# A change to a kernel

A Trainium2 kernel in Tile for eight cores. Each change is traced through the code before it is run; then its result is given, and at the end why.

## The inputs

From the reference program:

~~~python
kernel_name = 'mk_hybrid_d1_jaxref_r8_34913c'
~~~

The reference program's inputs, by name, type and shape, before any split over the cores:

~~~text
L0_attn_a_x: bfloat16 [16, 256, 128]
L0_attn_a_rms_w: bfloat16 [128]
L0_attn_a_in_W: bfloat16 [128, 512]
L0_attn_a_in_b: bfloat16 [512]
L0_attn_a_conv_w: bfloat16 [256, 4]
L0_attn_a_conv_b: bfloat16 [256]
L0_attn_a_A_log: bfloat16 [256, 16]
L0_attn_a_dbc_W: bfloat16 [256, 48]
L0_attn_a_dbc_b: bfloat16 [48]
L0_attn_a_dup_W: bfloat16 [16, 256]
L0_attn_a_dup_b: bfloat16 [256]
L0_attn_a_out_W: bfloat16 [256, 128]
L0_attn_a_out_b: bfloat16 [128]
L0_attn_b_W_in: bfloat16 [512, 128]
L0_attn_b_b_in: bfloat16 [512]
L0_attn_b_W_out: bfloat16 [128, 128]
L0_attn_b_b_out: bfloat16 [128]
L0_ffn_gate_w: bfloat16 [16, 128]
L0_ffn_expert_bias: bfloat16 [16]
L0_ffn_w_gate: bfloat16 [16, 128, 128]
L0_ffn_w_up: bfloat16 [16, 128, 128]
L0_ffn_w_down: bfloat16 [16, 128, 128]
L0_ffn_shared_gate_w: bfloat16 [128, 128]
L0_ffn_shared_up_w: bfloat16 [128, 128]
L0_ffn_shared_down_w: bfloat16 [128, 128]
~~~

## The kernel

This version passes the check below. Parts that the changes do not touch are left out, as marked.

~~~python
import numpy as np
import ml_dtypes
import concourse.bass as bass
from concourse import mybir
BF = mybir.dt.bfloat16
F32 = mybir.dt.float32
HF = mybir.dt.float16
ALU = mybir.AluOpType
# ... lines 9 to 14 stand in the diff
    nc = tc.nc
    V, S, G, T, Q = nc.vector, nc.scalar, nc.gpsimd, nc.tensor, nc.sync
    bf = ml_dtypes.bfloat16
    NB, NT, E = 2, 256, 16
    x_in = ins["L0_attn_a_x"]
    out = outs[0]
    ident_d = nc.inline_tensor(np.eye(128, dtype=np.float32).astype(bf), name="ident_c")
    cst = tc.sbuf_pool(name="cst", bufs=1)
    wk = tc.sbuf_pool(name="wk", bufs=2)
    one = tc.sbuf_pool(name="one", bufs=1)
    pw = tc.psum_pool(name="pw", bufs=6)
    pa = tc.psum_pool(name="pa", bufs=2)
    with cst as cst, wk as wk, one as one, pw as pw, pa as pa, \
            tc.manual_schedule(engines={ET.Activation, ET.SP, ET.DVE, ET.Pool, ET.PE}), \
            nc.allow_low_precision("bf16 operands, fp32 accumulation"), \
            nc.allow_non_contiguous_dma(reason="small parameter loads"):
        x0s = []
        for b in range(NB):
            x0 = cst.tile([128, 2, 128], BF, name=f"x0_{b}")
            Q.dma_start(out=x0[:], in_=x_in[b, :, :].rearrange("(p c) d -> p c d", c=2))
            x0s.append(x0)
        ident = cst.tile([128, 128], BF, name="ident")
        S.dma_start(out=ident[:], in_=ident_d[:, :])
        inW = cst.tile([128, 512], BF, name="inW")
        S.dma_start(out=inW[:], in_=ins["L0_attn_a_in_W"][:, :])
        cwb = wk.tile([128, 256, 4], BF, name="cwb", tag="hc", bufs=4)
        S.dma_start(out=cwb[:], in_=ins["L0_attn_a_conv_w"][:, :].unsqueeze(0).to_broadcast([128, 256, 4]))
        def col(name, key, n):
            t = cst.tile([128, n], BF, name=name)
            Q.dma_start(out=t[:], in_=ins[key][:].rearrange("(n p) -> p n", p=128))
# ... lines 45 to 48 left out
        cwn_b = cst.tile([128, 2, 4], BF, name="cwn_b")
        Q.dma_start(out=cwn_b[:], in_=ins["L0_attn_a_conv_w"][:, :].rearrange("(h p) k -> p h k", p=128))
        dbcW = cst.tile([128, 2, 49], BF, name="dbcW")
        V.memset(dbcW[:], 0.0)
        dsrc = ins["L0_attn_a_dbc_W"][:, :].rearrange("(h p) n -> p h n", p=128)
        S.dma_start(out=dbcW[:, :, 0:16], in_=dsrc[:, :, 0:16])
        S.dma_start(out=dbcW[:, :, 17:49], in_=dsrc[:, :, 16:48])
        dbcb = cst.tile([49, 1], BF, name="dbcb")
        V.memset(dbcb[:], 1.0)
        Q.dma_start(out=dbcb[0:16, :], in_=ins["L0_attn_a_dbc_b"][0:16].rearrange("(n o) -> n o", o=1))
        Q.dma_start(out=dbcb[17:49, :], in_=ins["L0_attn_a_dbc_b"][16:48].rearrange("(n o) -> n o", o=1))
        dupW = cst.tile([17, 256], BF, name="dupW")
        S.dma_start(out=dupW[0:16, :], in_=ins["L0_attn_a_dup_W"][:, :])
        S.dma_start(out=dupW[16:17, :], in_=ins["L0_attn_a_dup_b"][:].rearrange("(o n) -> o n", o=1))
        alog = cst.tile([128, 2, 16], BF, name="alog")
        Q.dma_start(out=alog[:], in_=ins["L0_attn_a_A_log"][:, :].rearrange("(h p) n -> p h n", p=128))
        def bcrow(name, key, n, eng=Q):
            t = cst.tile([128, n], BF, name=name)
            eng.dma_start(out=t[:], in_=ins[key][:].unsqueeze(0).to_broadcast([128, n]))
            return t
        outb = bcrow("outb", "L0_attn_a_out_b", 128, S)
        outW = cst.tile([128, 2, 128], BF, name="outW")
        mhalf = cst.tile([128, 4], F32, name="mhalf")
        G.memset(mhalf[:], -0.5)
        ones1 = cst.tile([1, 128], BF, name="ones1")
        identh = cst.tile([128, 128], HF, name="identh")
        rmsw = cst.tile([128, 1], F32, name="rmsw")
        Wc = cst.tile([128, 4, 256], HF, name="Wc")
# ... lines 77 to 79 left out
        x1b = cst.tile([128, 2], F32, name="x1b")
        dbcbf = cst.tile([49, 1], F32, name="dbcbf")
        negA = cst.tile([128, 2, 16], F32, name="negA")
        WT = {nm: cst.tile([128, 17, 128], BF, name=nm + "_T") for nm in ("w_gate", "w_up", "w_down")}
        WinT = cst.tile([128, 512], BF, name="WinT")
        WoT = cst.tile([128, 128], BF, name="WoT")
        gwT = cst.tile([128, 16], BF, name="gwT")
        eb2 = cst.tile([128, 16], F32, name="eb2")
        bin_r = cst.tile([1, 512], BF, name="bin_r")
        late = {}
        def late_loads():
            Q.dma_start(out=outW[:], in_=ins["L0_attn_a_out_W"][:, :].rearrange("(h p) n -> p h n", p=128))
            late["ebias"] = bcrow("ebias", "L0_ffn_expert_bias", 16)
            late["bout"] = bcrow("bout", "L0_attn_b_b_out", 128)
            Q.dma_start(out=bin_r[:], in_=ins["L0_attn_b_b_in"][:].rearrange("(o n) -> o n", o=1))
            Q.dma_start_transpose(out=gwT[:], in_=ins["L0_ffn_gate_w"][:, :])
            for nm in ("w_gate", "w_up", "w_down"):
                Q.dma_start_transpose(out=WT[nm][:, 16, :], in_=ins["L0_ffn_shared_" + nm[2:] + "_w"][:, :])
                Q.dma_start_transpose(out=WT[nm][:, 0:16, :].rearrange("d e i -> d (e i)"),
                                      in_=ins["L0_ffn_" + nm][:, :, :].rearrange("e i d -> (e i) d"))
            Q.dma_start_transpose(out=WinT[:], in_=ins["L0_attn_b_W_in"][:, :])
            Q.dma_start_transpose(out=WoT[:], in_=ins["L0_attn_b_W_out"][:, :])
        AF_ = cst.tile([128, 2, 2 * 16 * 32 + 2], BF, name="AQK")
# ... lines 103 to 129 stand in the diff
            G.memset(AQ[:, :, :, 10:12], 1.0)
            G.memset(AK[:, :, :, 8:10], 0.25)
            for b in range(NB):
                G.memset(Vgs[b][:], 1.0)
        def ln_stats(x, nm, rows):
            st = wk.tile([128, 2, 6], F32, name="st" + nm)
            mv = wk.tile([128, 2, 2], F32, name="mv" + nm)
            for c in range(2):
                V.bn_stats(out=st[:, c, :], in_=x[:, c, :])
            for c in range(2):
                V.bn_aggr(out=mv[:, c, :], in_=st[:, c, :])
            n = len(rows)
            ve = wk.tile([128, 2, n], F32, name="ve" + nm)
            for i, (mu, ad) in enumerate(rows):
                V.tensor_scalar(out=ve[:, :, i:i + 1], in0=mv[:, :, 1:2], scalar1=mu, scalar2=ad, op0=ALU.mult, op1=ALU.add)
            rs = wk.tile([128, 2, n], F32, name="rs" + nm)
            G.tensor_tensor(out=rs[:].rearrange("p c n -> p (c n)"), in0=ve[:].rearrange("p c n -> p (c n)"),
                            in1=mhalf[:, 0:2 * n], op=ALU.pow)
            return mv, rs
        def normed(x, mv, rs, i, nm, dt=HF):
            t = wk.tile([128, 2, 128], dt, name=nm, bufs=1 if dt == F32 else 2)
            eng = G if dt == F32 else V
            for c in range(2):
                eng.tensor_scalar(out=t[:, c, :], in0=x[:, c, :], scalar1=mv[:, c, 0:1], scalar2=rs[:, c, i:i + 1],
                                op0=ALU.subtract, op1=ALU.mult)
            return t
        def transp2(src, nm):
            ps = pw.tile([128, 2, 128], HF, name="tps" + nm, tag="w")
            for c in range(2):
                T.transpose(out=ps[:, c, :], in_=src[:, c, :], identity=identh[:])
            return ps
        def pre_stats(b):
            x0 = x0s[b]
            e1, e2 = 1e-5, 1e-6
            mv, rs = ln_stats(x0, "A", [(1.0, e1), (1.0 + e2, e1 * e2)])
            hT = wk.tile([128, 3 + NT], HF, name="hT")
            V.memset(hT[:, 0:3], 0.0)
            return dict(b=b, x0=x0, mv=mv, rs=rs, hT=hT)
        def pre_h(m):
            h = normed(m["x0"], m["mv"], m["rs"], 1, "hA")
            m["tp"] = transp2(h, "A")
        def pre_hT(m):
            V.tensor_scalar(out=m["hT"][:, 3:].rearrange("m (p c) -> m c p", c=2), in0=m["tp"][:], scalar1=rmsw[:], scalar2=None, op0=ALU.mult)
# ... lines 173 to 198 left out
        def pre_dbc(m):
            b, x1 = m["b"], m["x1"]
            pd = pw.tile([49, NT], F32, name="pd", tag="w")
            for hf in range(2):
                T.matmul(out=pd[:], lhsT=dbcW[:, hf, :], rhs=x1[:, hf, :], start=(hf == 0), stop=(hf == 1))
            dbc = wk.tile([49, NT], HF, name="dbcT")
            V.tensor_scalar(out=dbc[:], in0=pd[:], scalar1=dbcbf[:], scalar2=None, op0=ALU.add)
            bcd = nc.dram_tensor(f"bcd{b}", [32, NT], HF)
            Q.dma_start(out=bcd[:, :], in_=dbc[17:49, :])
            m["BC"] = BC = []
            for i in range(2):
                t = wk.tile([128, 16, NT], HF, name=f"bc{i}", tag="bc", bufs=4)
                for z in range(0, 16, 4):
                    Q.dma_start(out=t[:, z:z + 4, :], in_=bcd[16 * i + z:16 * i + z + 4, :].unsqueeze(0).to_broadcast([128, 4, NT]))
                BC.append(t)
            pu = m["pu"] = pw.tile([128, 2, NT], F32, name="pu", tag="w")
            for hf in range(2):
                T.matmul(out=pu[:, hf, :], lhsT=dupW[:, 128 * hf:128 * hf + 128], rhs=dbc[0:17, :], start=True, stop=True)
        def pre_g(m):
            pg = pw.tile([128, 2, NT], F32, name="pg", tag="w")
            for hf in range(2):
                T.matmul(out=pg[:, hf, :], lhsT=inW[:, 256 + 128 * hf:384 + 128 * hf], rhs=m["hT"][:, 3:], start=True, stop=True)
            sg = m["sg"] = wk.tile([128, 2, NT], HF, name="sgT")
            for hf in range(2):
                S.activation(out=sg[:, hf, :], in_=pg[:, hf, :], func=AF.Silu, bias=inb[:, 2 + hf:3 + hf])
        def pre_base(m):
            base = m["base"] = wk.tile([128, 2, 128], F32, name="baseA", tag="base", bufs=3)
            xn = normed(m["x0"], m["mv"], m["rs"], 0, "xnA", F32)
            G.tensor_tensor(out=base[:], in0=xn[:], in1=m["x0"][:], op=ALU.add)
            G.tensor_tensor(out=base[:], in0=base[:], in1=outb[:].unsqueeze(1).to_broadcast([128, 2, 128]), op=ALU.add)
        def sp_abs(m):
            m["ab"] = ab = wk.tile([128, 2, NT], F32, name="ab", tag="sq", bufs=1)
            for hf in range(2):
                S.activation(out=ab[:, hf], in_=m["pu"][:, hf], func=AF.Abs)
        def sp_log(m):
            ab = m["ab"]
            for hf in range(2):
                S.activation(out=ab[:, hf], in_=ab[:, hf], func=AF.Exp, scale=-1.0)
            for hf in range(2):
                S.activation(out=ab[:, hf], in_=ab[:, hf], func=AF.Ln, bias=1.0)
        def sp_dl(m):
            pu, ab = m["pu"], m["ab"]
            m["dl"] = dl = pw.tile([128, 2, NT], F32, name="dl", tag="w")
            m["dx"] = dx = wk.tile([128, 2, NT], HF, name="dx")
            for hf in range(2):
# ... lines 244 to 333 stand in the diff
            rep = wk.tile([128, 2, 16], F32, name="rep")
            V.tensor_scalar(out=sc[:], in0=sc[:], scalar1=1.0, scalar2=1e-9, op0=ALU.add, op1=ALU.max)
            for c in range(2):
                V.max(out=m8[:, c, :], in_=sel[:, c, :])
            for c in range(2):
                V.match_replace(out=rep[:, c, :], in_to_replace=m8[:, c, :], in_values=sel[:, c, :], imm_value=-3e38)
            V.scalar_tensor_tensor(out=sc[:], in0=rep[:], scalar=-1e38, in1=sc[:], op0=ALU.is_lt, op1=ALU.mult)
            sm = wk.tile([128, 2], F32, name="sm")
            V.reduce_sum(out=sm[:], in_=sc[:], axis=AX)
            V.reciprocal(out=sm[:], in_=sm[:])
            cb = wk.tile([128, 2, 16], HF, name="cb")
            V.scalar_tensor_tensor(out=cb[:], in0=sc[:], scalar=2.826, in1=sm[:].unsqueeze(2).to_broadcast([128, 2, 16]),
                                   op0=ALU.mult, op1=ALU.mult)
# ... lines 347 to 422 stand in the diff
            s2 = wk.tile([128, 2, 32], F32, name="s2")
            V.reduce_sum(out=s2[:], in_=sq[:], axis=AX)
# ... lines 425 to 430 stand in the diff
                for g in range(4):
                    for c in range(2):
# ... lines 433 to 503 stand in the diff
            gr = wk.tile([128, 2, 16, 8], F32, name="gr", bufs=1)
            V.tensor_tensor(out=gr[:], in0=Gt[:], in1=rd[:].unsqueeze(3).to_broadcast([128, 2, 16, 8]), op=ALU.mult)
            O = wk.tile([128, 2, 16, 8], HF, name="O")
            V.tensor_tensor(out=O[:], in0=pav[:, :, :, 0:8], in1=gr[:], op=ALU.mult)
# ... lines 508 to 523 stand in the diff
                (recv,) = cc.sems
                cc.remote_dma_broadcast_einops(every[:], x[:].rearrange("p c d -> p (c d)"), remote_sem=recv, repeat="R p f -> S p R f")
# ... lines 526 to 532 stand in the diff
        V.tensor_copy(out=identh[:], in_=ident[:])
        V.tensor_copy(out=rmsw[:], in_=rmsw_b[:])
        pre_h(m0)
        wc(0)
        wc(1)
        pre_hT(m0)
        wc(2)
        wc(3)
        pre_px(m0, 0)
        pre_px(m0, 1)
        cg = consts()
        next(cg)
        pre_h(m1)
        next(cg)
        next(cg)
        pre_hT(m1)
        for _ in cg:
            pass
        pre_x1(m0)
        pre_g(m0)
        pre_px(m1, 0)
        pre_dbc(m0)
        pre_px(m1, 1)
# ... lines 556 to 615 stand in the diff
~~~

## The check

Each version is built for the chip and then run in the instruction-level simulator with its race detector on. The run must end, and the outputs must be finite and agree with the reference within bounds. A version can fail by a data race, a semaphore race, a deadlock, NaN or inf, wrong values, a read of memory that it has not written, or a refusal by the build. The simulator fills memory that was never written with NaN and refuses most reads of bytes that still belong to an earlier tile. Tile gives a tile its slot at its first write; tiles of one tag take their slots in the order in which the code first writes them, while other ready work may be reordered; a deadlock over slots is found when the kernel is built.

## Change 1, to the kernel above

~~~diff
--- before.py
+++ after.py
@@ -9,6 +9,7 @@
 AF = mybir.ActivationFunctionType
 AX = mybir.AxisListType.X
 ET = mybir.EngineType
+SILU, LNEXP, SQRT = "silu_and_others", "natural_log_exp_and_others", "sqrt_and_others"
 def input_shard_spec():
     return {"L0_attn_a_x": (("core_a", "core_b", "hbm"), None, None)}
 def kernel(tc, ins, outs):
@@ -103,27 +104,56 @@
         AQ = AF_[:, 0, 2:1026].rearrange("p (c h r) -> p c h r", c=2, h=16)
         AK = AF_[:, 1, 0:1024].rearrange("p (c h r) -> p c h r", c=2, h=16)
         Vgs = [cst.tile([128, 2, 16, 9], BF, name=f"Vg{b}") for b in range(NB)]
+        class Ev:
+            t = None
+            def set(self, dt=0.0):
+                self.t = now[0] + dt
+        now = [0.0]
+        free = {"V": 0.0, "A": 0.0, "P": 0.0, "-": 0.0}
         table = [None]
+        streams = []
         def use_table(nm):
-            if table[0] != nm:
+            if nm and table[0] != nm:
                 S.preload_act_table_set(nm)
                 table[0] = nm
-        def run(main, *fillers):
-            fillers = list(fillers)
-            while True:
+        def piece(eng, dur, delay=0.0, ev=(), tab=None):
+            durs = dur if isinstance(dur, tuple) else (dur,)
+            return (eng, durs, delay, tuple(ev), tab)
+        def fork(gen, prio, t=None):
+            st = [prio, gen, now[0] if t is None else t, None]
+            st[3] = next(gen, None)
+            if st[3] is not None:
+                streams.append(st)
+        def pump():
+            while streams:
+                best = None
+                for st in streams:
+                    eng, durs, delay, evs, tab = st[3]
+                    if any(e.t is None for e in evs):
+                        continue
+                    ready = max([st[2]] + [e.t for e in evs]) + delay
+                    opts = []
+                    for e, d in zip(eng, durs):
+                        b = max(ready, free[e])
+                        if e == "A" and tab and table[0] != tab:
+                            b = max(ready, free[e] + 1.3)
+                        opts.append((b + d, b, e))
+                    end, b, e = min(opts)
+                    key = (round(b, 2), st[0], end)
+                    if best is None or key < best[0]:
+                        best = (key, st, b, end, e)
+                if best is None:
+                    raise RuntimeError("no stream can go on")
+                _, st, b, end, e = best
+                if e == "A":
+                    use_table(st[3][4])
+                if e != "-":
+                    free[e] = end
+                now[0] = st[2] = end
                 try:
-                    w = next(main)
-                except StopIteration as e:
-                    return e.value
-                acc = 0.0
-                while acc < w - 0.05 and fillers:
-                    try:
-                        acc += next(fillers[0])
-                    except StopIteration:
-                        fillers.pop(0)
-        def seq(*fs):
-            for f in fs:
-                yield from f
+                    st[3] = st[1].send(e)
+                except StopIteration:
+                    streams.remove(st)
         def late_memsets():
             G.memset(ones1[:], 1.0)
             G.memset(AF_[:], 0.0)
@@ -244,90 +274,175 @@
                 V.scalar_tensor_tensor(out=dl[:, hf], in0=pu[:, hf], scalar=0.0, in1=ab[:, hf], op0=ALU.max, op1=ALU.add)
             for hf in range(2):
                 V.tensor_tensor(out=dx[:, hf], in0=dl[:, hf], in1=m["x1"][:, hf], op=ALU.mult)
-        def mamba_exps(m, g):
-            hf, q = divmod(g, 4)
-            a = m["a", g] = wk.tile([128, 4, NT], F32, name="adec", tag="dist", bufs=10)
-            G.memset(a[:, :, 0:1], 0.0)
-            for n in range(4):
-                S.activation(out=a[:, n, 1:], in_=m["dl"][:, hf, 1:], func=AF.Exp,
-                             scale=negA[:, hf, 4 * q + n:4 * q + n + 1])
+        def mamba_exps(m, pr):
+            for g in range(8):
+                hf, q = divmod(g, 4)
+                yield piece("A", 1.43, 0.1, [m["ev_dl"], m["ev_a", g]], LNEXP)
+                a = m["a", g] = wk.tile([128, 4, NT], F32, name="adec", tag="dist", bufs=10)
+                G.memset(a[:, :, 0:1], 0.0)
+                for n in range(4):
+                    S.activation(out=a[:, n, 1:], in_=m["dl"][:, hf, 1:], func=AF.Exp,
+                                 scale=negA[:, hf, 4 * q + n:4 * q + n + 1])
+                m["ev_x", g].set()
         def mamba_bx(m, g):
             hf, q = divmod(g, 4)
-            bx = wk.tile([128, 4, NT], HF, name="bx", bufs=3)
+            bx = m["bx", g] = wk.tile([128, 4, NT], HF, name="bx", bufs=3)
             V.tensor_tensor(out=bx[:], in0=m["BC"][0][:, 4 * q:4 * q + 4, :],
                             in1=m["dx"][:, hf, :].unsqueeze(1).to_broadcast([128, 4, NT]), op=ALU.mult)
-            return bx
-        def mamba_acc(m, g, hc):
+        def mamba_hc(m, g):
             hf, q = divmod(g, 4)
+            yield piece("V" if g == 7 else "P", 0.62 if g == 7 else 2.08, 0.13)
+            bx = m["bx", g]
+            hc = wk.tile([128, 4, NT], HF, name="hc", bufs=4)
+            eng = V if g == 7 else G
+            eng.tensor_tensor(out=hc[:], in0=bx[:], in1=m["BC"][1][:, 4 * q:4 * q + 4, :], op=ALU.mult)
+            yield piece("-", 0.0, 0.1, [m["ev_acc", g - 1]] if g else [])
             for n in range(4):
                 T.matmul(out=m["py"][:, hf, :], lhsT=identh[:], rhs=hc[:, n, :],
                          start=(q + n == 0), stop=(q == 3 and n == 3))
-        def mamba_scan(m):
+            m["ev_acc", g].set()
+        def mamba(m, pr, ev_out, res):
+            for g in range(8):
+                for k in ("ev_x", "ev_a", "ev_acc", "ev_sc"):
+                    m[k, g] = Ev()
+            m["ev_dl"] = Ev()
+            for g in range(8):
+                if m["b"] == 0:
+                    m["ev_a", g].set()
+                else:
+                    m["ev_a", g] = m0["ev_sc", g - 2] if g >= 2 else m0["ev_x", 7]
+            fork(mamba_exps(m, pr), pr)
+            if m["b"]:
+                yield piece("A", 1.8, 0.0, [m0["ev_x", 1]], LNEXP)
+                sp_abs(m)
+                sp_log(m)
+            yield piece("V", 1.5)
+            sp_dl(m)
+            m["ev_dl"].set(-0.6)
             m["py"] = pa.tile([128, 2, NT], F32, name="py", tag="a")
             yg = m["yg"] = wk.tile([128, 2, NT], HF, name="yg")
-            bx = mamba_bx(m, 0)
-            yield 0.6
-            prev = None
+            yield piece("V", 0.6, 0.0, [m["ev_bc"]])
+            mamba_bx(m, 0)
             for g in range(8):
-                hf, q = divmod(g, 4)
                 if g < 7:
-                    nbx = mamba_bx(m, g + 1)
-                    yield 0.6
+                    yield piece("V", 0.6)
+                    mamba_bx(m, g + 1)
+                yield piece("V", 2.2, 0.1, [m["ev_x", g]])
+                bx = m["bx", g]
                 V.tensor_tensor_scan(out=bx[:].rearrange("p n t -> p (n t)"),
                                      data0=m["a", g][:].rearrange("p n t -> p (n t)"),
                                      data1=bx[:].rearrange("p n t -> p (n t)"),
                                      initial=0.0, op0=ALU.mult, op1=ALU.add)
+                m["ev_sc", g].set()
+                fork(mamba_hc(m, g), pr)
                 if g == 5:
+                    yield piece("V", 0.34, 0.0, [m["ev_acc", 3]])
                     V.tensor_tensor(out=yg[:, 0, :], in0=m["py"][:, 0, :], in1=m["sg"][:, 0, :], op=ALU.mult)
-                if prev is not None:
-                    mamba_acc(m, g - 1, prev)
-                hc = wk.tile([128, 4, NT], HF, name="hc", bufs=4)
-                eng = V if g == 7 else G
-                eng.tensor_tensor(out=hc[:], in0=bx[:], in1=m["BC"][1][:, 4 * q:4 * q + 4, :], op=ALU.mult)
-                prev = hc
-                bx = nbx
-                if g == 7:
-                    mamba_acc(m, g, hc)
-                yield 2.2
-        def mamba_out(m):
-            yg = m["yg"]
-            yield 1.0
+            yield piece("V", 0.34, 0.5, [m["ev_acc", 7]])
             V.tensor_tensor(out=yg[:, 1, :], in0=m["py"][:, 1, :], in1=m["sg"][:, 1, :], op=ALU.mult)
             po = pw.tile([128, 2, 128], F32, name="po", tag="w")
             for c in range(2):
                 for hf in range(2):
                     T.matmul(out=po[:, c, :], lhsT=yg[:, hf, :].rearrange("d (p c) -> d c p", c=2)[:, c, :], rhs=outW[:, hf, :],
                              start=(hf == 0), stop=(hf == 1))
-            yield 0.8
+            yield piece("V", 0.34, 0.7)
             x1o = wk.tile([128, 2, 128], F32, name="xres", tag="xr", bufs=4)
             V.tensor_tensor(out=x1o[:], in0=po[:], in1=m["base"][:], op=ALU.add)
-            return x1o
+            res["x"] = x1o
+            ev_out.set()
+        def ln_emit(x, nm, rows, res):
+            yield piece("V", 0.35 + 0.7, 0.13)
+            st = wk.tile([128, 2, 6], F32, name="st" + nm)
+            mv = wk.tile([128, 2, 2], F32, name="mv" + nm)
+            for c in range(2):
+                V.bn_stats(out=st[:, c, :], in_=x[:, c, :])
+            for c in range(2):
+                V.bn_aggr(out=mv[:, c, :], in_=st[:, c, :])
+            n = len(rows)
+            ve = wk.tile([128, 2, n], F32, name="ve" + nm)
+            for i, (mu, ad) in enumerate(rows):
+                V.tensor_scalar(out=ve[:, :, i:i + 1], in0=mv[:, :, 1:2], scalar1=mu, scalar2=ad, op0=ALU.mult, op1=ALU.add)
+            yield piece("P", 0.33 + 0.33 * n, 0.1)
+            rs = wk.tile([128, 2, n], F32, name="rs" + nm)
+            G.tensor_tensor(out=rs[:].rearrange("p c n -> p (c n)"), in0=ve[:].rearrange("p c n -> p (c n)"),
+                            in1=mhalf[:, 0:2 * n], op=ALU.pow)
+            yield piece("V", 0.52, 0.1)
+            xn = normed(x, mv, rs, n - 1, "xn" + nm)
+            ps = transp2(xn, nm)
+            yield piece("V", 0.2, 0.45)
+            xT = wk.tile([128, 256], HF, name="xT" + nm)
+            V.tensor_copy(out=xT[:], in_=ps[:].rearrange("d c p -> d (c p)"))
+            res.update(mv=mv, rs=rs, xT=xT)
         groups = [[16]] + [list(range(i, i + 2)) for i in range(0, 16, 2)]
-        flags = set()
-        def ffn(x, b, li, last, pool=()):
-            mv, rs = ln_stats(x, "F", [(1.0, 1e-5)])
-            yield 0.8
-            xn = normed(x, mv, rs, 0, "xnF")
-            ps = transp2(xn, "F")
-            yield 0.6
-            xT = wk.tile([128, 256], HF, name="xTF")
-            V.tensor_copy(out=xT[:], in_=ps[:].rearrange("d c p -> d (c p)"))
-            pgt = pw.tile([128, 2, 16], F32, name="pgt", tag="w")
-            for c in range(2):
-                T.matmul(out=pgt[:, c, :], lhsT=xT[:, 128 * c:128 * c + 128], rhs=gwT[:], start=True, stop=True)
-            sc = wk.tile([128, 2, 16], F32, name="sc")
-            use_table("silu_and_others")
-            S.activation(out=sc[:], in_=pgt[:], func=AF.Tanh, scale=0.5)
-            sg = wk.tile([128, 17, 256], HF, name="sgF")
-            def gate(g):
+        def ffn_gate(f, pr):
+            sg = f["sg"] = wk.tile([128, 17, 256], HF, name="sgF")
+            for gi, g in enumerate(groups):
                 n = len(g)
+                yield piece("A", 0.05 + 0.214 * n, 0.3 if gi == 0 else 0.0, [f["ev_tanh"]], SILU)
                 ph = pw.tile([128, 2, 256], F32, name="ph", tag="w")
                 for i, e in enumerate(g):
-                    T.matmul(out=ph[:, i, :], lhsT=WT["w_gate"][:, e, :], rhs=xT[:], start=True, stop=True)
+                    T.matmul(out=ph[:, i, :], lhsT=WT["w_gate"][:, e, :], rhs=f["xT"][:], start=True, stop=True)
                 S.activation(out=sg[:, g[0]:g[0] + n, :], in_=ph[:, 0:n, :], func=AF.Silu)
-            for g in groups[:4]:
-                gate(g)
-            yield 0.8
+                f["ev_g", gi].set()
+        def ffn_up(f, pr):
+            b = f["b"]
+            for gi, g in enumerate(groups):
+                n = len(g)
+                yield piece("V", 0.07 + 0.266 * n, 0.15, [f["ev_g", gi]])
+                if gi == 0:
+                    t = f["t", 4] = wk.tile([128, 1, 256], HF, name="ttS", tag=f"ttS{b}", bufs=1)
+                    o = 0
+                else:
+                    q, o = divmod(g[0], 4)
+                    if o == 0:
+                        f["t", q] = wk.tile([128, 4, 256], HF, name="ttF", tag=f"ttF{b}", bufs=4)
+                    t = f["t", q]
+                pu = pw.tile([128, 2, 256], F32, name="puF", tag="w")
+                for i, e in enumerate(g):
+                    T.matmul(out=pu[:, i, :], lhsT=WT["w_up"][:, e, :], rhs=f["xT"][:], start=True, stop=True)
+                V.tensor_tensor(out=t[:, o:o + n, :], in0=pu[:, 0:n, :], in1=f["sg"][:, g[0]:g[0] + n, :], op=ALU.mult)
+                if gi == 0:
+                    fork(ffn_down(f, 4), pr)
+                elif o == 2:
+                    fork(ffn_comb(f, q), pr - 0.1)
+        def ffn_down(f, q):
+            yield piece("-", 0.0, 0.2, [f["ev_d0"]] if q < 4 else [])
+            if q == 4:
+                f["py"] = pa.tile([128, 2, 128], F32, name="pyF", tag="a")
+            f["nd"] += 1
+            es = [16] if q == 4 else list(range(4 * q, 4 * q + 4))
+            for i, e in enumerate(es):
+                for c in range(2):
+                    T.matmul(out=f["py"][:, c, :], lhsT=f["t", q][:, i, 128 * c:128 * c + 128], rhs=WT["w_down"][:, e, :],
+                             start=(q == 4 and c == 0), stop=(f["nd"] == 5 and i == 3), skip_group_check=True)
+            if q == 4:
+                f["ev_d0"].set()
+            if f["nd"] == 5:
+                f["ev_d"].set()
+        def ffn_comb(f, q):
+            e = yield piece(f["ceng"], (0.6, 2.1)[:len(f["ceng"])], 0.13, [f["ev_cb", q]])
+            t = f["t", q]
+            eng = V if e == "V" else G
+            eng.tensor_tensor(out=t[:], in0=t[:], in1=f["cB"][:, 4 * q:4 * q + 4, :], op=ALU.mult)
+            yield from ffn_down(f, q)
+        def ffn(x, b, li, last, pr, ev_out, res, ceng="V"):
+            f = dict(b=b, ev_tanh=Ev(), ev_d0=Ev(), ev_d=Ev(), nd=0, ceng=ceng)
+            for gi in range(len(groups)):
+                f["ev_g", gi] = Ev()
+            for q in range(4):
+                f["ev_cb", q] = Ev()
+            yield from ln_emit(x, "F", [(1.0, 1e-5)], f)
+            xT = f["xT"]
+            pgt = pw.tile([128, 2, 16], F32, name="pgt", tag="w")
+            for c in range(2):
+                T.matmul(out=pgt[:, c, :], lhsT=xT[:, 128 * c:128 * c + 128], rhs=gwT[:], start=True, stop=True)
+            yield piece("A", 0.1, 0.4, (), SILU)
+            sc = wk.tile([128, 2, 16], F32, name="sc")
+            S.activation(out=sc[:], in_=pgt[:], func=AF.Tanh, scale=0.5)
+            f["ev_tanh"].set()
+            fork(ffn_gate(f, pr), pr)
+            fork(ffn_up(f, pr), pr + 0.05)
+            yield piece("V", 1.85, 0.15)
             sel = wk.tile([128, 2, 16], F32, name="sel")
             V.tensor_tensor(out=sel[:], in0=sc[:], in1=eb2[:].unsqueeze(1).to_broadcast([128, 2, 16]), op=ALU.add)
             m8 = wk.tile([128, 2, 8], F32, name="m8")
@@ -347,76 +462,81 @@
             pc = pw.tile([16, 256], HF, name="pc", tag="w")
             for c in range(2):
                 T.transpose(out=pc[:, 128 * c:128 * c + 128], in_=cb[:, c, :], identity=identh[:])
-            yield 0.5
+            yield piece("V", 0.2, 0.45)
             cT = wk.tile([16, 256], HF, name="cT")
             V.tensor_copy(out=cT[:], in_=pc[:])
             cd = nc.dram_tensor(f"cd{b}_{li}", [16, 256], HF)
             Q.dma_start(out=cd[:, :], in_=cT[:])
-            cB = wk.tile([128, 16, 256], HF, name="cB", tag="bc", bufs=4)
-            for z in range(0, 16, 4):
-                Q.dma_start(out=cB[:, z:z + 4, :], in_=cd[z:z + 4, :].unsqueeze(0).to_broadcast([128, 4, 256]))
-            for g in groups[4:]:
-                gate(g)
-            flags.add((b, li))
-            yield 1.5
-            py = pa.tile([128, 2, 128], F32, name="pyF", tag="a")
-            first = [True]
-            def up(g, dst):
-                n = len(g)
-                pu = pw.tile([128, 2, 256], F32, name="puF", tag="w")
-                for i, e in enumerate(g):
-                    T.matmul(out=pu[:, i, :], lhsT=WT["w_up"][:, e, :], rhs=xT[:], start=True, stop=True)
-                V.tensor_tensor(out=dst[:, 0:n, :], in0=pu[:, 0:n, :], in1=sg[:, g[0]:g[0] + n, :], op=ALU.mult)
-            def down(e, src):
-                for c in range(2):
-                    T.matmul(out=py[:, c, :], lhsT=src[:, 128 * c:128 * c + 128], rhs=WT["w_down"][:, e, :],
-                             start=first[0], stop=(e == 15), skip_group_check=True)
-                    first[0] = False
-            tts = wk.tile([128, 1, 256], HF, name="ttS", tag=f"ttS{b}", bufs=1)
-            up(groups[0], tts[:])
-            down(16, tts[:, 0, :])
-            yield 0.01
-            def comb(q, t):
-                eng = G if q in pool else V
-                eng.tensor_tensor(out=t[:], in0=t[:], in1=cB[:, 4 * q:4 * q + 4, :], op=ALU.mult)
-                for i in range(4):
-                    down(4 * q + i, t[:, i, :])
-            pend = []
-            for q in range(4):
-                t = wk.tile([128, 4, 256], HF, name="ttF", tag=f"ttF{b}", bufs=3)
-                up(groups[1 + 2 * q], t[:, 0:2, :])
-                up(groups[2 + 2 * q], t[:, 2:4, :])
-                pend.append((q, t))
-                if q >= 2:
-                    comb(*pend.pop(0))
-                yield 0.01
-            for p in pend:
-                comb(*p)
-            yield 0.8
+            cB = f["cB"] = wk.tile([128, 16, 256], HF, name="cB", tag="bc", bufs=4)
+            for z in range(4):
+                Q.dma_start(out=cB[:, 4 * z:4 * z + 4, :], in_=cd[4 * z:4 * z + 4, :].unsqueeze(0).to_broadcast([128, 4, 256]))
+                f["ev_cb", z].set(5.4 + 0.8 * z)
+            yield piece("V", 0.34, 0.8, [f["ev_d"]])
             xo = wk.tile([128, 2, 128], BF if last else F32, name="xfin" if last else "xres2", tag="xfin" if last else "xr", bufs=2 if last else 4)
-            V.tensor_tensor(out=xo[:], in0=py[:], in1=x[:], op=ALU.add)
-            return xo
-        def attn_prep(x, b):
-            Vg = Vgs[b]
+            V.tensor_tensor(out=xo[:], in0=f["py"][:], in1=x[:], op=ALU.add)
+            res["x"] = xo
+            ev_out.set()
+        def attn_base(m, x):
+            yield piece("P", 2.9, 0.0)
+            X = normed(x, m["mv"], m["rs"], 0, "XB", F32)
+            base = m["base"] = wk.tile([128, 2, 128], F32, name="baseB", tag="base", bufs=3)
+            G.tensor_tensor(out=base[:], in0=X[:], in1=x[:], op=ALU.add)
+            G.tensor_tensor(out=base[:], in0=base[:], in1=late["bout"][:].unsqueeze(1).to_broadcast([128, 2, 128]), op=ALU.add)
+            m["ev_base"].set()
+        def attn_vg(m, P4s, b):
+            Vg = m["Vg"] = Vgs[b]
+            Gt = m["Gt"] = wk.tile([128, 2, 16, 8], HF, name="Gt")
+            for c in range(2):
+                for dst, r in ((Vg[:, c, :, 0:8], 2), (Gt[:, c, :, :], 3)):
+                    e = yield piece("AV", (0.17, 0.2), 0.0)
+                    if e == "A":
+                        S.copy(out=dst, in_=P4s[c][:, :, r, :])
+                    else:
+                        V.tensor_copy(out=dst, in_=P4s[c][:, :, r, :])
+        def attn_clamp(m, g):
+            d = m["ds"][g] = wk.tile([128, 4, 2, 256], BF, name="dist", tag="dist", bufs=10)
+            AT = m["AT"]
+            for j in range(4):
+                e = yield piece("AV", (0.48, 0.6), 0.1, [m["ev_AT"], m["ev_go"]])
+                ph = pw.tile([128, 2, 256], F32, name="psq", tag="w")
+                for kc in range(2):
+                    T.matmul(out=ph[:, kc, :], lhsT=AT[1][32 * j:32 * j + 12, g, 128 * kc:128 * kc + 128],
+                             rhs=AT[0][32 * j:32 * j + 12, g, :], start=True, stop=True)
+                if e == "A":
+                    S.activation(out=d[:, j, :, :], in_=ph[:], func=AF.Relu)
+                else:
+                    V.tensor_scalar(out=d[:, j, :, :], in0=ph[:], scalar1=0.0, scalar2=None, op0=ALU.max)
+            m["ev_c", g].set()
+        def attn_av(m, g):
+            yield piece("-", 0.0, 0.2)
+            d, Vg = m["ds"][g], m["Vg"]
+            for hd in range(4 * g, 4 * g + 4):
+                for qc in range(2):
+                    for kc in range(2):
+                        T.matmul(out=m["pav"][:, qc, hd, :], lhsT=d[:, hd % 4, kc, 128 * qc:128 * qc + 128], rhs=Vg[:, kc, hd, :],
+                                 start=(hd + qc + kc == 0), stop=(kc == 1), skip_group_check=True)
+            if g == 3:
+                m["ev_av"].set()
+        def attn(x, b, pr, ev_out, res, ev_sqrt, ev_lnexp):
             e1 = 1e-5
-            mv, rs = ln_stats(x, "B", [(1.0, e1), (1.0 + e1, e1 * e1)])
-            yield 1.1
-            xn = normed(x, mv, rs, 1, "xnB")
-            ps = transp2(xn, "B")
-            yield 0.5
-            xT = wk.tile([128, 256], HF, name="xTB")
-            V.tensor_copy(out=xT[:], in_=ps[:].rearrange("d c p -> d (c p)"))
-            Gt = wk.tile([128, 2, 16, 8], HF, name="Gt")
+            m = dict(ev_AT=Ev(), ev_go=Ev(), ev_av=Ev(), ev_base=Ev(), ds={})
+            for g in range(4):
+                m["ev_c", g] = Ev()
+            yield from ln_emit(x, "B", [(1.0, e1), (1.0 + e1, e1 * e1)], m)
+            xT = m["xT"]
+            fork(attn_base(m, x), pr + 0.5)
             P4s = []
             for c in range(2):
                 pp = pw.tile([128, 512], F32, name="pp", tag="w")
                 T.matmul(out=pp[:], lhsT=ones1[:], rhs=bin_r[:], start=True, stop=False)
                 T.matmul(out=pp[:], lhsT=xT[:, 128 * c:128 * c + 128], rhs=WinT[:], start=False, stop=True)
                 P4s.append(pp[:].rearrange("t (h r i) -> t h r i", h=16, r=4))
-            yield 0.6
+            yield piece("V", 0.8, 0.6)
             for c in range(2):
                 V.tensor_scalar(out=AQ[:, c, :, 0:8], in0=P4s[c][:, :, 0, :], scalar1=-2.0, scalar2=None, op0=ALU.mult)
                 V.tensor_copy(out=AK[:, c, :, 0:8], in_=P4s[c][:, :, 1, :])
+            fork(attn_vg(m, P4s, b), pr + 0.3)
+            yield piece("V", 1.9)
             sq = wk.tile([128, 2, 32, 8], F32, name="sq", tag="sq", bufs=1)
             for i, A_ in enumerate((AQ, AK)):
                 V.tensor_tensor(out=sq[:, i].rearrange("p (c h) r -> p c h r", c=2), in0=A_[:, :, :, 0:8], in1=A_[:, :, :, 0:8], op=ALU.mult)
@@ -425,6 +545,7 @@
             hi = AF_[:, :, 0:1024].rearrange("p s (g r) -> p s g r", r=32)
             V.tensor_copy(out=hi[:, :, :, 10], in_=s2[:])
             V.tensor_tensor(out=hi[:, :, :, 11], in0=s2[:], in1=hi[:, :, :, 10], op=ALU.subtract)
+            yield piece("-", 0.0, 0.1)
             pss = []
             for i, A_ in enumerate((AQ, AK)):
                 ps = pw.tile([128, 4, 256], BF, name="psT", tag="w")
@@ -433,71 +554,38 @@
                         T.transpose(out=ps[:, g, 128 * c:128 * c + 128],
                                     in_=A_[:, c, 4 * g:4 * g + 4, :].rearrange("p h r -> p (h r)"), identity=ident[:])
                 pss.append(ps)
-            for c in range(2):
-                if b == 0:
-                    S.copy(out=Vg[:, c, :, 0:8], in_=P4s[c][:, :, 2, :])
-                    S.copy(out=Gt[:, c, :, :], in_=P4s[c][:, :, 3, :])
-                else:
-                    V.tensor_copy(out=Vg[:, c, :, 0:8], in_=P4s[c][:, :, 2, :])
-                    V.tensor_copy(out=Gt[:, c, :, :], in_=P4s[c][:, :, 3, :])
-            X = normed(x, mv, rs, 0, "XB", F32)
-            base = wk.tile([128, 2, 128], F32, name="baseB", tag="base", bufs=3)
-            G.tensor_tensor(out=base[:], in0=X[:], in1=x[:], op=ALU.add)
-            G.tensor_tensor(out=base[:], in0=base[:], in1=late["bout"][:].unsqueeze(1).to_broadcast([128, 2, 128]), op=ALU.add)
-            yield 1.0
-            AT = []
+            AT = m["AT"] = []
             for i in range(2):
+                e = yield piece("AV", (0.9, 0.6), 0.9 if i == 0 else -0.5)
                 t = wk.tile([128, 4, 256], BF, name=f"AT{i}", bufs=2)
-                if i and b == 0:
+                if e == "A":
                     S.copy(out=t[:], in_=pss[i][:])
                 else:
                     V.tensor_copy(out=t[:], in_=pss[i][:])
                 AT.append(t)
-            return dict(AT=AT, Gt=Gt, Vg=Vg, base=base)
-        def attn_s(m, on_act):
-            AT = m["AT"]
-            ds = m["ds"] = []
+            m["ev_AT"].set(0.3)
+            m["ev_go"].set()
             for g in range(4):
-                d = wk.tile([128, 4, 2, 256], BF, name="dist", tag="dist", bufs=10)
-                ds.append(d)
-                for j in range(4):
-                    ph = pw.tile([128, 2, 256], F32, name="psq", tag="w")
-                    for kc in range(2):
-                        T.matmul(out=ph[:, kc, :], lhsT=AT[1][32 * j:32 * j + 12, g, 128 * kc:128 * kc + 128],
-                                 rhs=AT[0][32 * j:32 * j + 12, g, :], start=True, stop=True)
-                    if j in on_act:
-                        S.activation(out=d[:, j, :, :], in_=ph[:], func=AF.Relu)
-                    else:
-                        V.tensor_scalar(out=d[:, j, :, :], in0=ph[:], scalar1=0.0, scalar2=None, op0=ALU.max)
-                if on_act:
-                    attn_sqrt(m, g)
-                yield 1.5 if on_act else 2.4
-        def attn_sqrt(m, g):
-            use_table("sqrt_and_others")
-            S.activation(out=m["ds"][g][:], in_=m["ds"][g][:], func=AF.Sqrt)
-        def attn_w(m):
-            ds, Vg = m["ds"], m["Vg"]
-            use_table("natural_log_exp_and_others")
-            pav = m["pav"] = pa.tile([128, 2, 16, 9], F32, name="pav", tag="a")
-            first = True
-            for q in range(0, 8, 2):
-                d = ds[q // 2]
+                fork(attn_clamp(m, g), pr + 0.01 * g)
+            for g in range(4):
+                yield piece("A", 1.8, 0.1, [m["ev_c", g], ev_sqrt], SQRT)
+                S.activation(out=m["ds"][g][:], in_=m["ds"][g][:], func=AF.Sqrt)
+            m["pav"] = pa.tile([128, 2, 16, 9], F32, name="pav", tag="a")
+            for g in range(4):
+                d = m["ds"][g]
                 ls = []
+                yield piece("A", 1.9, 0.0, [ev_lnexp], LNEXP)
                 for z in range(2):
                     l = wk.tile([128, 2, 2, 256], F32, name="lw")
                     S.activation(out=l[:], in_=d[:, 2 * z:2 * z + 2], func=AF.Ln, bias=1e-4)
                     ls.append(l)
                 for z in range(2):
+                    yield piece("A", 0.95, 0.0, (), LNEXP)
                     S.activation(out=d[:, 2 * z:2 * z + 2], in_=ls[z][:], func=AF.Exp, scale=-2.0)
-                for hd in range(2 * q, 2 * q + 4):
-                    for qc in range(2):
-                        for kc in range(2):
-                            T.matmul(out=pav[:, qc, hd, :], lhsT=d[:, hd % 4, kc, 128 * qc:128 * qc + 128], rhs=Vg[:, kc, hd, :],
-                                     start=first, stop=(kc == 1), skip_group_check=True)
-                            first = False
-                yield 3.9
-        def attn_post(m):
-            Gt, base, pav = m["Gt"], m["base"], m["pav"]
+                fork(attn_av(m, g), pr)
+            res["ev_act"].set()
+            yield piece("V", 1.5, 0.6, [m["ev_av"]])
+            Gt, pav = m["Gt"], m["pav"]
             rd = wk.tile([128, 2, 16], F32, name="rd")
             V.tensor_scalar(out=rd[:], in0=pav[:, :, :, 8], scalar1=1e-4, scalar2=None, op0=ALU.add)
             V.reciprocal(out=rd[:], in_=rd[:])
@@ -508,16 +596,17 @@
             ps = pw.tile([128, 2, 128], HF, name="tpsO", tag="w")
             for c in range(2):
                 T.transpose(out=ps[:, c, :], in_=O[:, c].rearrange("p h i -> p (h i)"), identity=identh[:])
-            yield 0.6
+            yield piece("V", 0.2, 0.5)
             OT = wk.tile([128, 2, 128], HF, name="OT")
             V.tensor_copy(out=OT[:], in_=ps[:])
             po = pw.tile([128, 2, 128], F32, name="poB", tag="w")
             for c in range(2):
                 T.matmul(out=po[:, c, :], lhsT=OT[:, c, :], rhs=WoT[:], start=True, stop=True)
-            yield 0.6
+            yield piece("V", 0.34, 0.5, [m["ev_base"]])
             xo = wk.tile([128, 2, 128], F32, name="xres3", tag="xr", bufs=4)
-            V.tensor_tensor(out=xo[:], in0=po[:], in1=base[:], op=ALU.add)
-            return xo
+            V.tensor_tensor(out=xo[:], in0=po[:], in1=m["base"][:], op=ALU.add)
+            res["x"] = xo
+            ev_out.set()
         def gather(x, b):
             every = wk.tile([128, 8, 256], BF, name=f"every{b}", tag="dist", bufs=10)
             with tc.collective(replica_groups=[list(range(8))], shared_outs=[every[:]], sems=1) as cc:
@@ -526,7 +615,7 @@
                 cc.wait_inc(recv, 16, acquire=[every[:]])
             o = out[:, :, :].rearrange("(r b) (p c) d -> b p r (c d)", b=2, c=2)
             Q.dma_start(out=o[b], in_=every[:])
-        use_table("silu_and_others")
+        use_table(SILU)
         m0 = pre_stats(0)
         m1 = pre_stats(1)
         late_memsets()
@@ -556,60 +645,35 @@
         sp_abs(m0)
         pre_x1(m1)
         pre_g(m1)
-        use_table("natural_log_exp_and_others")
+        use_table(LNEXP)
         S.activation(out=negA[:], in_=alog[:], func=AF.Exp)
         V.tensor_scalar(out=negA[:], in0=negA[:], scalar1=-1.0, scalar2=None, op0=ALU.mult)
         pre_base(m0)
         sp_log(m0)
-        sp_dl(m0)
         pre_dbc(m1)
+        pre_base(m0)
         pre_base(m1)
         late_loads()
-        for g in range(8):
-            mamba_exps(m0, g)
-            if g == 1:
-                sp_abs(m1)
-                sp_log(m1)
-        scan0 = mamba_scan(m0)
-        for g in range(5):
-            next(scan0)
-        sp_dl(m1)
-        for _ in scan0:
-            pass
-        for g in range(8):
-            mamba_exps(m1, g)
-        scan1 = mamba_scan(m1)
-        V.tensor_scalar(out=eb2[:], in0=late["ebias"][:], scalar1=2.0, scalar2=None, op0=ALU.mult)
-        xa = run(mamba_out(m0), scan1)
-        xa = run(ffn(xa, 0, 0, False), scan1)
-        res = {}
-        def chain1():
-            yield from scan1
-            x = yield from mamba_out(m1)
-            res["xb"] = yield from ffn(x, 1, 0, False)
-        def chain0():
-            x = yield from attn_post(aa)
-            res["xa"] = yield from ffn(x, 0, 1, True)
-        c1 = chain1()
-        aa = run(attn_prep(xa, 0), c1)
-        while (1, 0) not in flags:
-            next(c1)
-        run(attn_s(aa, (0, 1, 2, 3)), c1)
-        for _ in c1:
-            pass
-        w0 = attn_w(aa)
-        next(w0)
-        ab = run(attn_prep(res["xb"], 1), w0)
-        run(attn_s(ab, ()), w0)
-        for _ in w0:
-            pass
-        for g in range(4):
-            attn_sqrt(ab, g)
-        run(chain0())
-        w1 = attn_w(ab)
-        for _ in w1:
-            pass
-        gather(res["xa"], 0)
-        xb = run(attn_post(ab))
-        xb = run(ffn(xb, 1, 1, True))
-        gather(xb, 1)
+        m0["ev_bc"], m1["ev_bc"] = Ev(), Ev()
+        m0["ev_bc"].t, m1["ev_bc"].t = 0.0, 8.0
+        R = [dict(ev_act=Ev()), dict(ev_act=Ev())]
+        done = Ev()
+        done.t = 0.0
+        evs = {k: Ev() for k in ("m0", "m1", "f00", "f10", "a0", "a1", "f01", "f11")}
+        def batch0():
+            yield from mamba(m0, 1, evs["m0"], R[0])
+            V.tensor_scalar(out=eb2[:], in0=late["ebias"][:], scalar1=2.0, scalar2=None, op0=ALU.mult)
+            yield from ffn(R[0]["x"], 0, 0, False, 1, evs["f00"], R[0])
+            yield from attn(R[0]["x"], 0, 1, evs["a0"], R[0], done, done)
+            yield from ffn(R[0]["x"], 0, 1, True, 4, evs["f01"], R[0])
+        def batch1():
+            yield from mamba(m1, 2, evs["m1"], R[1])
+            yield from ffn(R[1]["x"], 1, 0, False, 2, evs["f10"], R[1])
+            yield from attn(R[1]["x"], 1, 2, evs["a1"], R[1], R[0]["ev_act"], evs["f01"])
+        fork(batch0(), 1, 0.0)
+        fork(batch1(), 2, 0.0)
+        pump()
+        gather(R[0]["x"], 0)
+        fork(ffn(R[1]["x"], 1, 1, True, 1, evs["f11"], R[1]), 1)
+        pump()
+        gather(R[1]["x"], 1)
~~~

### Trace

1. Hunks in order.
- Constants: three table names.
- Scheduler: `run`/`seq` give way to `Ev`, `piece`, `fork` and `pump`. `pump` decides the order in which code is emitted. `late_memsets` is unchanged.
- Mamba: `mamba_exps`, `mamba_hc` and `mamba` become streams. Tags touched: `dist` (10), `bx` (3), `hc` (4), `w` (6 PSUM), `a` (2 PSUM).
- FFN: split into gate, up, down and comb streams. `ttF` bufs go from 3 to 4, and `cB` uses `bc` (4).
- Attention: split into base, vg, clamp, av and main streams. Tags `w`, `dist`, `lw`, `base`, `xr`.
- Tail: `sp_dl(m0)` moves into `mamba`, `pre_base(m0)` appears a second time, and two batches are forked and pumped.

2. Does the second `pre_base(m0)` break the `base` tag? It has 3 slots. The first baseA of m0 has no reader outside its own call, so it is free again once its two Pool adds end. `m["base"]` then names the second tile. m0 and m1 hold two slots, and baseB comes after m0's is read. Only work is wasted.

3. Does `dist` (10) hold? m0 takes 8 slots. m1's g=0 and 1 wait on `m0["ev_x", 7]` and take slots 9 and 10. For g≥2, m1 waits on `m0["ev_sc", g - 2]`, so one m0 scan has already been emitted for each new tile. That line keeps the live count at 10.

4. Does PSUM tag `a` (2) hold? The tile gets its slot at its first matmul. Per batch the order is `py`, `pyF`, `pav`, `pyF`, each read before the next one's first write, so there is at most one per batch. This fits.

5. Tag `bx`: `bx = m["bx", g] = wk.tile([128, 4, NT], HF, name="bx", bufs=3)`. Both batches share its three slots. A slot is freed only after the scan and then the multiply in `mamba_hc` that reads `bx`. Within a batch, `mamba_bx(m, g + 1)` is emitted before scan g, so two tiles are unscanned at that point. Question: can m1's bx be emitted between m0's? In the old code m1's scan began only after scan0 was drained (`for _ in scan0: pass`). The new code has no event that makes m1's first two bx wait for m0's scans; the first one's piece waits only on `m["ev_bc"]`, set to 8.0. The pump must be run by hand.

6. Rule: the lowest `round(b,2)` wins, then the lowest prio. The scan piece is `piece("V", 2.2, 0.1, ...)`, and `ready = max(...) + delay` adds 0.1 even to the stream's own time. So an m0 scan directly after its bx starts at free+0.1, while a waiting m1 piece with delay 0 starts at free. The m1 piece wins despite prio 2.

7. First trips.
- m0 `sp_dl`: V 0–1.5, ev_dl = 0.9.
- exps m0 g0: A 1.0–2.43. g1: 2.53–3.96.
- m0 bx0: V 1.5–2.1. bx1: 2.1–2.7. scan0: 2.8–5.0.
- m1's A piece waits for `ev_x` 1 = 3.96 and has delay 0. It beats exps g2 at 4.06 and runs 3.96–5.76.
- exps g2: 5.76–7.19. g3: 7.29–8.72. g4: to 10.25. g5: to 11.78. g6: to 13.31. g7: to 14.84.
- m0 bx2: V 5.0–5.6. scan1 is ready at 5.7, and m1's `sp_dl` not before 5.76, so scan1 runs 5.7–7.9.
- m0 bx3: 7.9–8.5 (tie, prio 1).

8. Middle trips.
- scan2 is ready at 8.6; m1 `sp_dl` can start at 8.5 and wins: 8.5–10.0.
- Tie at 10.0: m0 scan2, 10.0–12.2. m0 bx4: 12.2–12.8.
- scan3 is ready at 12.9; m1 bx0 at 12.8 wins: 12.8–13.4.
- m0 scan3: 13.4–15.6. m0 bx5: 15.6–16.2.
- scan4 is ready at 16.3; m1 bx1 at 16.2 wins.

The emitted Vector order is therefore: m0 bx4, m1 bx0, m0 scan3, m0 bx5, m1 bx1, m0 scan4.

9. Slots at m1 bx1.
- m0 bx4: unscanned, scan4 comes next after it.
- m0 bx5: unscanned.
- m1 bx0: unscanned. m1's scan0 follows m1 bx1 in its own generator.

All three slots are held, and m1 bx1 asks for a fourth. Earlier tiles cannot help: bx3 and older have scans already emitted and their Pool multiplies can drain, but their slots are the ones the three live tiles already use. To free a slot, one of scan4, scan5 or m1 scan0 must run, and each is emitted on Vector after m1 bx1.

10. Could scan4 slip ahead of the blocked write? The kernel runs under `tc.manual_schedule(engines={ET.Activation, ET.SP, ET.DVE, ET.Pool, ET.PE})`, which names DVE, so the order read from the code is the emitted one. The Trainium skill's VectorE queue is strict FIFO (the PSUM page), so a blocked instruction at its head holds the scans behind it. The first write waits for a slot, the slot waits for the Pool multiply, the multiply waits for a scan, and the scan stands behind the write. The cycle closes.

11. Does step 8 hang on a tight margin? The decisive comparisons are 8.5 against 8.6, 12.8 against 12.9 and 16.2 against 16.3, each a full 0.1 and so unaffected by rounding to two digits. m1's exps g0 wait for `ev_x` 7 = 14.84, but bx1 does not wait for them. No Pool or "-" piece uses `free["V"]`.

12. Remaining places. `hc` (4): accumulations have engine "-" and follow promptly, so few are live. Tag `w`: attention holds two `pp` and two `psT`, the other batch one, plus one transient tile, giving six. `bc`: `cB` follows m0's BC reads. The accumulation flags of `pyF` start only at q == 4, c == 0, and the other groups wait for `ev_d0`. None of these comes before step 9.

13. Weighing: the emission order is fixed by the pump's arithmetic, not by a race, so the shortage of `bx` slots arises in every build. It is met while slots are assigned, before any value is computed. The one doubt is whether the builder would move scan4 ahead of the blocked bx. The forecast is a deadlock over the `bx` slots, found at build.

Verdict before the run: it deadlocks (chance of passing: 10 in 100).

### Result

The version deadlocked.

~~~text
concourse.bass_interp.DeadlockException: Deadlock detected!
Tile bx_463 (needed by I-464, InstTensorTensor from kernel.py::290) is waiting for a slot of tag 'bx' (without tag= or offset=, a tile's tag is its name) of pool 'wk' (bufs=3); all of that tag's slots are held by bx_436, bx_440, bx_459.
If the tiles on a line above must be live at the same time, raise bufs= for their tag or give some of them another tag.
Core 0, ins I-471, InstTensorScalarPtr from kernel.py::332 deadlocked waiting for instruction I-464, InstTensorTensor from kernel.py::290 to start in instruction I-471
Core 0, ins I-483, InstTensorTensor from kernel.py::290 deadlocked waiting for instruction I-464, InstTensorTensor from kernel.py::290 to start in instruction I-483
Core 0, ins I-483, InstTensorTensor from kernel.py::290 deadlocked waiting for instruction I-471, InstTensorScalarPtr from kernel.py::332 to start in instruction I-483
Core 0, ins I-485, InstTensorTensor from kernel.py::298 deadlocked waiting for instruction I-471, InstTensorScalarPtr from kernel.py::332 to complete in instruction I-485
Core 0, ins I-487, InstMemset from kernel.py::282 deadlocked waiting for instruction I-485, InstTensorTensor from kernel.py::298 to start in instruction I-487
Core 0, ins I-492, InstTensorScalarPtr from kernel.py::332 deadlocked waiting for instruction I-483, InstTensorTensor from kernel.py::290 to start in instruction I-492
Core 0, ins I-494, InstMemset from kernel.py::282 deadlocked waiting for instruction I-487, InstMemset from kernel.py::282 to start in instruction I-494
Core 0, ins I-495, InstActivation from kernel.py::284 deadlocked waiting for instruction I-487, InstMemset from kernel.py::282 to start in instruction I-495
Core 0, ins I-496, InstActivation from kernel.py::284 deadlocked waiting for instruction I-495, InstActivation from kernel.py::284 to start in instruction I-496
Core 0, ins I-496, InstActivation from kernel.py::284 deadlocked waiting for ins
~~~

## Trying a fix

Steps 8 to 10 found this fault: bx_463, first written by I-464, is m1's bx1, and bx_436, bx_440 and bx_459 fill the three slots. Scan I-471 stands behind that write. A repair must hold two unscanned tiles per batch, hence four slots.

~~~diff
--- before.py
+++ after.py
@@ -287,5 +287,5 @@
         def mamba_bx(m, g):
             hf, q = divmod(g, 4)
-            bx = m["bx", g] = wk.tile([128, 4, NT], HF, name="bx", bufs=3)
+            bx = m["bx", g] = wk.tile([128, 4, NT], HF, name="bx", bufs=4)
             V.tensor_tensor(out=bx[:], in0=m["BC"][0][:, 4 * q:4 * q + 4, :],
                             in1=m["dx"][:, hf, :].unsqueeze(1).to_broadcast([128, 4, NT]), op=ALU.mult)
~~~

A new bx meets at most three others whose scans Vector has still to issue, so four slots suffice; older tiles wait only for Pool multiplies, which the pump emits soon after their scans. At g=7 the multiply is on Vector, but that batch then has no unscanned tile. The cost is 2 KiB per partition beside the larger ttF. The main risks are space in left-out lines and a later slot or PSUM shortage that this deadlock hid. Chance of passing: 72 in 100.

The patched version passed the check.

The run confirms that one more `bx` slot ends the deadlock and that no later slot, PSUM or space shortage stops the build; the patched version was not run on a chip. The patch cures the fault and gives up no overlap or part of the change, only 2 KiB per partition. It does not show that four is the least count for another emission order. The sentence that a repair must hold two unscanned tiles per batch is too strict: an event that held m1's first `bx` until m0's last scan was emitted would also break this cycle with three slots, but it would give up the interleaving. The printed code shows no second place to mend.

## Why change 1 failed

A first write must not wait for a slot whose freeing depends, directly or through other engines, on an instruction emitted behind it on the same in-order engine. Here the Pool multiply frees the slot, and it depends on a Vector scan that stands behind the write. The rule follows from slots given at first write and from the Vector order kept under `tc.manual_schedule`. Nothing in `pump` counts slots. Before the change, `scan1` could begin only after `for _ in scan0: pass`, so at most two tiles were unscanned at once and `bufs=3` sufficed.

On a chip. The build stops while the instructions are being ordered, so no program exists and nothing reaches a chip.

The trace in hindsight. The forecast was right, and by the real cause. Steps 7 to 9 decided it: recounted, the times 12.8 against 12.9 and 16.2 against 16.3 hold, and the emission order gives exactly the holders in the message. One side remark is false: step 12 ends "None of these comes before step 9", but the `hc` multiplies of m0's scans 0 to 3 are emitted at 5.13, 8.03, 12.33 and 15.73 on Pool, before m1 bx1 at 16.2. The forecast does not rest on it, since the message names only `bx` as short of slots. Step 10 inferred from the `manual_schedule` line that Vector order is kept; the message bears this out, since I-471 waits for I-464 to start. Step 3 closed `dist` for the mamba tiles only, and step 12's six-tile sum for `w` is loose. The failing run stopped before attention and tested neither; the pass of the patched version shows that both tags suffice in the order it emits, without proving the six-tile sum.

To carry over. When a change interleaves two producers that share a slot tag on one in-order engine, run the new emission order by hand and, at each first write, count the tiles whose freeing still depends on an instruction emitted behind that write on its engine; that count must leave a slot free. A tile that waits only for work on another engine, itself not held up by anything behind the write, does not count: m0's bx5 is emitted at 15.6, before the Pool multiply of scan3 at 15.73, and still gets its slot.
